# A change to a kernel

A Trainium2 kernel in raw Bass. Each change is traced through the code before it is run; then its result is given, and at the end why.

## The inputs

From the reference program:

~~~python
kernel_name = 'mk_perceiver_d1_seqx_r2_ca53b5'
~~~

The reference program's inputs, by name, type and shape:

~~~text
x: float32 [8, 64, 512]
ctx_1024: float32 [8, 1601, 512]
mask_BxS2_ik0: int32 [8, 1601]
L0_xattn_q_w: float32 [512, 512]
L0_xattn_q_b: float32 [512]
L0_xattn_k_w: float32 [512, 512]
L0_xattn_k_b: float32 [512]
L0_xattn_v_w: float32 [512, 512]
L0_xattn_v_b: float32 [512]
L0_attn_W_q: float32 [512, 512]
L0_ffn_gate_w: float32 [512, 8]
L0_ffn_gate_b: float32 [8]
L0_ffn_w1: float32 [8, 512, 2048]
L0_ffn_b1: float32 [8, 2048]
L0_ffn_w2: float32 [8, 2048, 512]
L0_ffn_b2: float32 [8, 512]
~~~

## The kernel

This version passes the check below. Parts that the changes do not touch are left out, as marked.

~~~python
from contextlib import ExitStack
import concourse.bass as bass
from concourse import mybir
ALU = mybir.AluOpType
ACT = mybir.ActivationFunctionType
AX = mybir.AxisListType
F32 = mybir.dt.float32
F32R = mybir.dt.float32r
BF16 = mybir.dt.bfloat16
I32 = mybir.dt.int32
U32 = mybir.dt.uint32
P = 128
BANK = 512
B, S, D = 8, 64, 512
T = B * S
TT = T // P
C = D // P
LK = 1601
HD = 32
HPC = P // HD
KT = -(-LK // P)
KP = KT * P
KC = 402
NKC = 4
LKP = KC * NKC
CC = KP // NKC
# ... lines 27 to 32 stand in the diff
def steps_of(last):
    steps = []
    for h in range(2):
        v = [("v", h, j) for j in range((KT + 1) // 2)]
        k = [] if h and last else [("k", 1 - h, j) for j in range(2 * NKC)]
# ... lines 38 to 51 left out
TPH = KT // 2 + 1
# ... lines 53 to 57 left out
    last = j - PTD if j >= PTD else max(m for m in range(NPT) if m % PTD == j) - NPT
    return last + 1 + PTD
def layer(nc, x, ctxT, mask, qwT, kwT, vwT, wqT, bias3, gate_w, gate_b, w1, b1, w2, b2, out):
    with ExitStack() as top:
        def sem(name):
            return top.enter_context(nc.semaphore(name))
        def sb(stack, name, shape, dt):
            return stack.enter_context(nc.sbuf_tensor(name, shape, dt))
        work = [top.enter_context(nc.psum_tensor(f"work{i}", [P, BANK], F32)) for i in range(4)]
        ptp = [top.enter_context(nc.psum_tensor(f"ptp{i}", [P, BANK], F32)) for i in range(3)]
        pv = top.enter_context(nc.psum_tensor("pv", [P, BANK], F32))
        ident = sb(top, "ident", [P, P], F32)
        ones = sb(top, "ones", [P, P], F32)
# ... lines 71 to 73 left out
        with ExitStack() as m:
            kw = [sb(m, f"kw_{n}", [P, C, D], F32R) for n in ("hi", "lo")]
            vw = [sb(m, f"vw_{n}", [P, C, D], F32R) for n in ("hi", "lo")]
            cx = [sb(m, f"cx_{n}", [P, C, KP], F32R) for n in ("hi", "lo")]
            kk = [sb(m, f"kk_{n}", [P, 2, LKP], F32R) for n in ("hi", "lo")]
# ... lines 79 to 81 left out
            qbd = [sb(m, f"qbd_{n}", [P, 2, 2, P], F32R) for n in ("hi", "lo")]
# ... lines 83 to 88 left out
            with ExitStack() as m2:
                vv = [sb(m2, f"vv_{n}", [P, KT, 2 * P], F32R) for n in ("hi", "lo")]
                pt = [sb(m2, f"pt_{n}", [P, PTD, 2, 2 * P], F32R) for n in ("hi", "lo")]
            xin = sb(m, "xin", [P, TT, D], F32)
            xnT = sb(m, "xnT", [P, C, T], F32)
            wraw = sb(m, "wraw", [P, C, D], F32)
            brow = sb(m, "brow", [3 * C, P], F32)
        with ExitStack() as m:
            xs = sb(m, "xs", [P, TT, D], F32)
# ... lines 98 to 104 stand in the diff
            logit = sb(m, "logit", [P, TT, E], F32)
# ... lines 106 to 127 stand in the diff
        consts = sem("constants_ready")
        chain = sem("vector_step")
        ln1 = sem("x_normalised")
        var_done, root_done = sem("variance_ready"), sem("root_ready")
        t_full = sem("pre_psum_full")
# ... lines 133 to 150 left out
        ld2 = [sem(f"late_load{i}") for i in range(6)]
        zeroed = sem("late_constants_ready")
        ob_done = sem("attention_bias_added")
        m_full, m_out = sem("mid_psum_full"), sem("mid_psum_copied")
        x_add, ln2 = sem("residual_added"), sem("residual_normalised")
# ... lines 156 to 161 stand in the diff
        w1_hi, w1_lo, w2_hi, w2_lo = sem("w1_hi"), sem("w1_lo"), sem("w2_hi"), sem("w2_lo")
        h_full, h_relu, h_hi, h_lo = sem("hidden_full"), sem("hidden_relu"), sem("hidden_hi"), sem("hidden_lo")
        p2_used = sem("w2_piece_used")
        y_out = sem("expert_output_added")
        stored = sem("output_stored")
        LASTB, LASTE = B - 1, E - 1
        yb = ptp + [pv]
        block = top.enter_context(nc.Block())
# ... lines 170 to 175 stand in the diff
            sp.dma_start(xin[:], x.rearrange("(t p) d -> p t d", p=P)).then_inc(ld_x, 16)
            sp.dma_start(brow[:], bias3).then_inc(ld_b, 16)
            sp.dma_start(wraw[:], qwT.rearrange("(c p) n -> p c n", p=P)).then_inc(ld_w[0], 16)
            def load_chunk(b, k, first=False):
                if not first:
                    own(sp, c_lo, NKC * b + k - 1)
                src = ctxT[b:b + 1] if isinstance(b, int) else ctxT[bass.ds(b, 1)]
                sp.dma_start(raw[:, k % 2], src[:, :, k * CC:(k + 1) * CC].rearrange(
                    "o (c p) n -> p (o c) n", p=P)).then_inc(ld_raw[k % 2], 16)
            def load_mask(b):
                src = mask[b:b + 1, :] if isinstance(b, int) else mask[bass.ds(b, 1), :]
                sp.dma_start(pr[:, 0, 0:LK].bitcast(I32), src.broadcast_to([P, LK])).then_inc(ld_mask, 16)
# ... lines 188 to 190 left out
            sp.wait_ge(t_full, 2 * C + 1)
            sp.dma_start(wraw[:], kwT.rearrange("(c p) n -> p c n", p=P)).then_inc(ld_w[1], 16)
            sp.wait_ge(w_lo, 1)
            sp.dma_start(wraw[:], vwT.rearrange("(c p) n -> p c n", p=P)).then_inc(ld_w[2], 16)
            load_chunk(0, 2)
            load_chunk(0, 3)
            with sp.Fori(0, LASTB) as b:
                for k in range(NKC):
                    load_chunk(b + 1, k)
                own(sp, pt_full, NPT * b + 3 * TPH)
                load_mask(b + 1)
            sp.wait_ge(att_over, 4)
            sp.dma_start(xs[:], x.rearrange("(t p) d -> p t d", p=P)).then_inc(ld2[0], 16)
# ... lines 204 to 245 stand in the diff
        def _(pool):
            pool.memset(ident[:], 0.0).then_inc(consts, 1)
            pool.memset(ones[:], 1.0).then_inc(consts, 1)
            pool.wait_ge(consts, 2)
            pool.affine_select(out=ident[:], in_=ident[:], compare_op=ALU.not_equal, fill=1.0, base=0,
                               pattern=[[-1, P]], channel_multiplier=1).then_inc(consts, 1)
# ... lines 252 to 255 left out
            def ctx_lo(b, k):
                own(pool, c_hi, NKC * b + k + 1)
                sl = slice(k * CC, (k + 1) * CC)
                pool.tensor_tensor(cx[1][:, :, sl], raw[:, k % 2], cx[0][:, :, sl].bitcast(F32),
                                   ALU.subtract).then_inc(c_lo, 1)
            for k in range(NKC):
                ctx_lo(0, k)
            with pool.Fori(1, B) as b:
                for k in range(NKC):
                    ctx_lo(b, k)
# ... lines 266 to 284 stand in the diff
                act.activation(dst, src, ACT.Copy).then_inc(signal, 1)
            def ctx_hi(b, k):
                act.wait_ge(ld_raw[k % 2], 16 * (2 * b + k // 2 + 1))
                copy(cx[0][:, :, k * CC:(k + 1) * CC], raw[:, k % 2], c_hi)
            def root(o):
# ... lines 290 to 294 left out
            for c in range(C):
                act.wait_ge(t_full, c + 1)
                copy(xnT[:, c], work[c][:], t_out)
# ... lines 298 to 300 left out
            for c in range(C):
                act.wait_ge(t_full, C + 2 + c)
                act.activation(qT[:, c], work[c][:], ACT.Identity, bias=biasT[:, c:c + 1]).then_inc(q_done, 1)
# ... lines 304 to 308 left out
            def key_hi(h, j, bank):
                k, m = j // 2, j % 2
                act.activation(kk[0][:, m, k * KC:(k + 1) * KC], work[bank][:, 0:KC], ACT.Identity,
                               bias=biasT[:, C + 2 * h + m:C + 2 * h + m + 1]).then_inc(kv_hi, 1)
# ... lines 313 to 325 left out
            def exponentials(b, r):
                act.wait_ge(nmx_done, 8 * b + r + 1)
                row = pr[:, r % 4, 0:LKP]
# ... lines 329 to 336 left out
            def body(b, last=False):
                for step in STEPS[last]:
# ... lines 339 to 345 left out
                    if kind == "w":
                        lo, hi = (0, TPH + 2) if a % 2 == 0 else (TPH + 2, 2 * TPH)
# ... lines 348 to 353 left out
            act.sem_inc(att_over, 1)
            act.wait_ge(att_over, 4)
            for c in range(C):
                act.activation(qT[:, c], qT[:, c], ACT.Identity,
                               bias=biasT[:, 2 * C + c:2 * C + c + 1]).then_inc(ob_done, 1)
            act.wait_ge(m_full, 5)
            copy(b1T[:], pv[:, 0:P], m_out)
            root(2)
            for t in range(TT):
                act.wait_ge(m_full, 6 + t)
                copy(hT[:, :, t * P:(t + 1) * P], yb[t][:].rearrange("p (c n) -> p c n", c=C), m_out)
            for c in range(C):
# ... lines 366 to 409 stand in the diff
            def products(dst, lhs, rhs, n=C):
                for c in range(n):
                    for i, j in PASSES:
                        last = pe.matmul(dst, lhs(i, c), rhs(j, c), start=(c == 0 and (i, j) == (0, 0)),
                                         stop=(c == n - 1 and (i, j) == (1, 0)))
                return last
            def plain(dst, lhs, rhs, n=C):
                for c in range(n):
                    last = pe.matmul(dst, lhs(c), rhs(c), start=(c == 0), stop=(c == n - 1))
                return last
# ... lines 420 to 426 left out
            pe.transpose(pv[:, 0:3 * C], brow[:], ident[0:3 * C, 0:3 * C]).then_inc(t_full, 1)
# ... lines 428 to 473 left out
            pe.sem_inc(pt_used, PTD)
            def turn(b, j):
                g, first = j // TPH, 2 * (j % TPH)
# ... lines 477 to 484 left out
            def weigh(b, j):
                g, first = j // TPH, 2 * (j % TPH)
# ... lines 487 to 496 left out
            def weighted(b, last, g):
                first, end = 2 * TPH * (g // 2), 2 * TPH * (g // 2 + 1)
# ... lines 499 to 515 left out
            pe.sem_inc(att_over, 1)
            pe.wait_ge(ob_done, C)
            for t in range(TT):
                for c in range(C):
                    last = pe.transpose(work[t][:, c * P:(c + 1) * P], qT[:, c, t * P:(t + 1) * P], ident[:])
                last.then_inc(m_full, 1)
            pe.wait_ge(ld2[4], 16)
            pe.transpose(pv[:, 0:P], b1r[:], ident[:]).then_inc(m_full, 1)
            def turn_tiles(k):
                for t in range(TT):
                    pe.wait_ge(ln2, k * TT + t + 1)
                    for c in range(C):
                        last = pe.transpose(yb[t][:, c * P:(c + 1) * P], hn[:, t, c * P:(c + 1) * P], ident[:])
                    last.then_inc(m_full, 1)
            pe.wait_ge(m_out, 1)
            turn_tiles(0)
            pe.wait_ge(m_out, 1 + TT)
            pe.wait_ge(ld2[1], 16)
            for m_ in range(C):
                plain(work[m_][:], lambda c: wq2[:, c, m_ * P:(m_ + 1) * P],
                      lambda c: hT[:, c]).then_inc(m_full, 1)
            pe.wait_ge(m_out, 1 + TT + C)
            for t in range(TT):
                plain(yb[t][:, 0:P], lambda c: hT[:, c, t * P:(t + 1) * P],
                      lambda c: gT[:, c, t * P:(t + 1) * P]).then_inc(m_full, 1)
            for t in range(TT):
                pe.wait_ge(pre_done, 2 * (t + 1))
                pe.matmul(work[t][:], pre[:, t], hn[:, t], start=True, stop=True).then_inc(m_full, 1)
            turn_tiles(1)
# ... lines 545 to 594 stand in the diff
            def step(ins):
                ins.then_inc(chain, 1)
                steps[0] += 1
            def join():
                dve.wait_ge(chain, steps[0])
            def layer_norm(src, dst, signal, o):
                st = stat[:, 0:24].rearrange("p (t s) -> p t s", t=TT)
                mv = stat[:, 24:32].rearrange("p (t s) -> p t s", t=TT)
                for t in range(TT):
                    step(dve.bn_stats(st[:, t], src[:, t]))
                join()
                for t in range(TT):
                    step(dve.bn_aggr(mv[:, t], st[:, t]))
                join()
                v, root, y, z = (stat[:, c:c + TT] for c in (40, 44, 32, 48))
                dve.tensor_scalar(v, mv[:, :, 1], EPS, None, ALU.add).then_inc(var_done, 1)
# ... lines 611 to 618 left out
                for t in range(TT):
                    dve.tensor_scalar(dst[:, t], src[:, t], mv[:, t, 0:1], stat[:, 32 + t:33 + t],
                                      ALU.subtract, ALU.mult).then_inc(signal, 1)
# ... lines 622 to 624 left out
            def convert_mask(b):
                dve.wait_ge(ld_mask, 16 * (b + 1))
                dve.tensor_scalar(negmask[:, 0:LK], pr[:, 0, 0:LK].bitcast(I32), 0.0, LOWEST,
                                  ALU.is_gt, ALU.mult).then_inc(mask_done, 1)
            join()
            convert_mask(0)
            for i, w in enumerate((kw, vw)):
                dve.wait_ge(w_hi, i + 1)
                dve.tensor_tensor(w[1][:], wraw[:], w[0][:].bitcast(F32), ALU.subtract).then_inc(w_lo, 1)
            def key_lo(h, j, bank):
                k, m = j // 2, j % 2
                sl = slice(k * KC, (k + 1) * KC)
                col = C + 2 * h + m
                dve.scalar_tensor_tensor(out=kk[1][:, m, sl], in0=work[bank][:, 0:KC],
                                         scalar=biasT[:, col:col + 1], in1=kk[0][:, m, sl].bitcast(F32),
                                         op0=ALU.add, op1=ALU.subtract).then_inc(w_free, 1)
            def query_blocks(b, h):
                def parts(a):
                    rows = slice(HD * a, HD * (a + 1))
                    cols = slice((a % 2) * S, (a % 2 + 1) * S)
                    tok = slice(b * S, (b + 1) * S) if isinstance(b, int) else bass.ds(b * S, S)
                    return qT[rows, 2 * h:2 * h + 2, tok], [q[rows, :, a // 2, cols] for q in qbd]
                for a in range(HPC):
                    src, (hi, lo) = parts(a)
                    dve.tensor_copy(hi, src).then_inc(qbd_done, 1)
                own(dve, qbd_done, (2 * b + h) * 2 * HPC + HPC)
                for a in range(HPC):
                    src, (hi, lo) = parts(a)
                    dve.tensor_tensor(lo, src, hi.bitcast(F32), ALU.subtract).then_inc(qbd_done, 1)
            def item(b, last, step):
# ... lines 655 to 661 left out
                elif kind == "v":
                    n = min(2, KT - 2 * k)
                    dve.tensor_tensor(vv[1][:, 2 * k:2 * k + n, :],
                                      bank[:, 0:n * 2 * P].rearrange("p (n d) -> p n d", n=n),
                                      vv[0][:, 2 * k:2 * k + n, :].bitcast(F32), ALU.subtract).then_inc(w_free, 1)
                elif kind == "s":
                    own(dve, w_full, count(b, last, step))
                    sl = slice(k * KC, (k + 1) * KC)
                    dve.tensor_tensor_reduce(pr[:, a % 4, sl], bank[:, 0:KC], negmask[:, sl], SCALE, LOWEST,
                                             ALU.add, ALU.max, smx[:, a, k:k + 1]).then_inc(w_free, 1)
                    if k == NKC - 1:
# ... lines 673 to 676 left out
                        dve.tensor_scalar(nmx[:, a:a + 1], nmx[:, a:a + 1], 1024.0, 1 / 1024.0,
                                          ALU.mult, ALU.mult).then_inc(nmx_done, 1)
# ... lines 679 to 681 left out
            def reciprocal(b, r):
# ... lines 683 to 685 left out
                dve.tensor_scalar(diag[:, r % 4], ident[:], rinv[:, r:r + 1], None, ALU.mult).then_inc(diag_done, 1)
            def pt_item(b, j):
                dve.wait_ge(pt_hi, NPT * b + j + 1)
                n = min(2, KT - 2 * (j % TPH))
                dve.tensor_tensor(pt[1][:, j % PTD, 0:n],
                                  ptp[j % PTD][:, 0:n * 2 * P].rearrange("p (n d) -> p n d", n=n),
                                  pt[0][:, j % PTD, 0:n].bitcast(F32), ALU.subtract).then_inc(pt_lo, 1)
            def group_out(b, last, g):
                dve.wait_ge(pt_used, NPT * b + TPH * (g + 1) + PTD)
                dve.wait_ge(w_free, count(b, last, ("r", g, 0)))
                for a in range(HPC):
                    rows, cols = slice(HD * a, HD * (a + 1)), slice(S * a, S * (a + 1))
# ... lines 698 to 700 left out
            def body(b, last=False):
                for step in STEPS[last]:
                    kind, a, j = step
                    if kind == "w":
                        lo, hi = (0, TPH + 2) if a % 2 == 0 else (TPH + 2, 2 * TPH)
# ... lines 706 to 725 left out
            dve.sem_inc(pt_lo, PTD)
            dve.sem_inc(pv_free, 1)
            dve.wait_ge(mask_done, 1)
            with dve.Fori(0, LASTB) as b:
# ... lines 730 to 733 left out
            dve.sem_inc(att_over, 1)
            dve.wait_ge(ld2[0], 16)
            for t in range(TT):
                dve.wait_ge(m_full, t + 1)
# ... lines 738 to 744 stand in the diff
                    r = slice(S * a, S * (a + 1))
                    dve.tensor_copy(pre[r, t, r], yb[t][r, r]).then_inc(pre_done, 1)
            for t in range(TT):
                dve.wait_ge(m_full, 18 + t)
# ... lines 749 to 763 stand in the diff
            join()
            for t in range(TT):
                step(dve.max_index(idx8[:, t], top8[:, t], logit[:, t]))
# ... lines 767 to 828 stand in the diff
    from concourse.bass_utils import run_bass_kernel_spmd
    def a(name):
        return np.asarray(inputs[name])
    ctxT = np.zeros((B, D, KP), np.float32)
    ctxT[:, :, :LK] = a("ctx_1024").transpose(0, 2, 1)
    arrays = {
        "x": a("x").reshape(T, D), "ctxT": ctxT, "mask": a("mask_BxS2_ik0"),
# ... lines 836 to 842 stand in the diff
    nc = bacc.Bacc("TRN2", target_bir_lowering=False, num_devices=1)
    args = [nc.dram_tensor(n, v.shape, mybir.dt.from_np(v.dtype), kind="ExternalInput").ap()
            for n, v in arrays.items()]
    out = nc.dram_tensor("out", (T, D), F32, kind="ExternalOutput").ap()
    layer(nc, *args, out)
    r = run_bass_kernel_spmd(nc, [arrays], core_ids=[0])
    return r.results[0]["out"].reshape(B, S, D)
~~~

## The check

Each version is built for the chip and then run in the instruction-level simulator with its race detector on. The run must end, and the outputs must be finite and agree with the reference within bounds. A version can fail by a data race, a semaphore race, a deadlock, NaN or inf, wrong values, a read of memory that it has not written, or a refusal by the build. The simulator fills memory that was never written with NaN and refuses most reads of bytes that still belong to an earlier tile. The race detector takes semaphore waits and drains, with what follows from them, as order. Queue order serves between TensorE's matmuls and transposes, except in the row-tile case below; on another engine it does not order a compute instruction's write after an earlier compute instruction's read, whatever the distance. It also counts as data races, when nothing orders them, two engines on one PSUM bank and 32-partition quadrant, reads included; two matmuls from different row tiles of one tiling mode into one bank and quadrant; and two Pool instructions in which different Q7 cores both read or both write the same 16 partitions, the cores being counted from each operand's start partition. A wait on an engine's compute instruction covers its earlier compute instructions. Most reads of SBUF or PSUM bytes last written under another tensor's name are refused, padding included.

## Change 1, to the kernel above

~~~diff
--- before.py
+++ after.py
@@ -27,6 +27,10 @@
 E, F = 8, 2048
 NP = F // 512
 FC = 4
+HB = FC // 2
+SLOTS = 256
+ST = SLOTS // P
+BLOCKS = T // SLOTS
 SCALE = float(HD) ** -0.5
 EPS = 1e-5
 LOWEST = -3.0e38
@@ -98,7 +102,7 @@
             hn = sb(m, "hn", [P, TT, D], F32)
             hT = sb(m, "hT", [P, C, T], F32)
             gw = sb(m, "gw", [P, C, E], F32)
-            gb = sb(m, "gb", [P, E], F32)
+            gb = sb(m, "gb", [P, TT, E], F32)
             b1r = sb(m, "b1r", [P, P], F32)
             b1T = sb(m, "b1T", [P, P], F32)
             b2s = sb(m, "b2s", [E, D], F32)
@@ -106,22 +110,37 @@
             top8 = sb(m, "top8", [P, TT, 8], F32)
             idx8 = sb(m, "idx8", [P, TT, 8], U32)
             idxf = sb(m, "idxf", [P, TT, 8], F32)
-            iota_e = sb(m, "iota_e", [P, E], F32)
+            iota_e = sb(m, "iota_e", [P, TT, E], F32)
+            iota_s = sb(m, "iota_s", [P, SLOTS], F32)
+            slot_id = sb(m, "slot_id", [P, BLOCKS, ST], F32)
+            before = sb(m, "before", [P, P], F32)
             wts = sb(m, "wts", [P, 4, TT], F32)
+            best = sb(m, "best", [P, 2, TT, E], F32)
+            chosen = sb(m, "chosen", [P, TT, E], F32)
+            place = sb(m, "place", [P, TT, BLOCKS * E], F32)
+            total = sb(m, "total", [P, 4], F32)
+            crowded = sb(m, "crowded", [P, 1], I32)
             cw = sb(m, "cw", [P, TT, E], F32)
             cw2 = sb(m, "cw2", [P, TT, E], F32)
             cwT = sb(m, "cwT", [E, T], F32)
-            pre = sb(m, "pre", [P, TT, P], F32)
-            xT = [sb(m, f"xT_{n}", [P, C, T], F32R) for n in ("hi", "lo")]
+            placeT = sb(m, "placeT", [E, T], F32)
+            place_e = sb(m, "place_e", [E, T], F32R)
+            ones_e = sb(m, "ones_e", [E, P], F32R)
+            xn = [sb(m, f"xn_{n}", [P, TT, D], F32R) for n in ("hi", "lo")]
             w1raw = sb(m, "w1raw", [P, 2, C, 512], F32)
             w2raw = sb(m, "w2raw", [P, 2, FC, D], F32)
             w1s = [sb(m, f"w1_{n}", [P, 2, C, 512], F32R) for n in ("hi", "lo")]
-            hf = sb(m, "hf", [P, 2, T], F32)
-            hs = [sb(m, f"h_{n}", [P, 2, FC, T], F32R) for n in ("hi", "lo")]
+            hf = sb(m, "hf", [P, FC, SLOTS], F32)
+            hs = [sb(m, f"h_{n}", [P, 2, FC, SLOTS], F32R) for n in ("hi", "lo")]
+            xg = [sb(m, f"xg_{n}", [P, C, SLOTS], F32R) for n in ("hi", "lo")]
+            pick = sb(m, "pick", [P, TT, SLOTS], F32R)
+            put = sb(m, "put", [P, ST, T], F32R)
+            ys = [sb(m, f"y_{n}", [P, ST, D], F32R) for n in ("hi", "lo")]
             with ExitStack() as m2:
                 w2s = [sb(m2, f"w2_{n}", [P, 2, FC, D], F32R) for n in ("hi", "lo")]
             wq2 = sb(m, "wq2", [P, C, D], F32)
             gT = sb(m, "gT", [P, C, T], F32)
+            pre = sb(m, "pre", [P, TT, P], F32)
         ld_x, ld_b, ld_w = sem("x_loaded"), sem("biases_loaded"), [sem(f"weight{i}_loaded") for i in range(3)]
         ld_raw = [sem(f"context_chunk_loaded{i}") for i in range(2)]
         ld_mask = sem("mask_loaded")
@@ -156,6 +175,12 @@
         pre_done = sem("self_scores_ready")
         gate_diff, gate_exp = sem("gate_difference"), sem("gate_exponential")
         x_hi, x_lo = sem("moe_input_hi"), sem("moe_input_lo")
+        chosen_done, place_done = sem("choice_ready"), sem("places_ready")
+        placeT_done, flag_done = sem("places_transposed"), sem("crowded_ready")
+        pick_done, xg_full, xg_hi, xg_lo = sem("pick_ready"), sem("gathered"), sem("gathered_hi"), sem("gathered_lo")
+        row_done, row_full, put_done = sem("expert_places_ready"), sem("places_broadcast"), sem("put_ready")
+        y_hi, y_lo, y_put = sem("output_hi"), sem("output_lo"), sem("output_scattered")
+        result_done = sem("result_ready")
         cw_done, cwT_done = sem("expert_weights_ready"), sem("expert_weights_transposed")
         ld_w1 = [sem(f"w1_loaded{i}") for i in range(2)]
         ld_w2 = [sem(f"w2_loaded{i}") for i in range(2)]
@@ -170,6 +195,11 @@
         def own(eng, sem, value):
             eng.wait_ge(sem, value)
             if not isinstance(value, int):
+                eng.nop(nofuse=True)
+        def overflow(eng, experts):
+            eng.wait_ge(flag_done, 1)
+            with eng.If(eng.value_load(crowded[0:1, 0:1], min_val=0, max_val=1) > 0):
+                experts(1)
                 eng.nop(nofuse=True)
         @block.sync
         def _(sp):
@@ -204,42 +234,38 @@
             sp.dma_start(b1r[:], b1.rearrange("e (k j) -> (e k) j", j=P)).then_inc(ld2[4], 16)
             sp.dma_start(wq2[:], wqT.rearrange("(c p) n -> p c n", p=P)).then_inc(ld2[1], 16)
             sp.dma_start(gw[:], gate_w.rearrange("(c p) n -> p c n", p=P)).then_inc(ld2[2], 16)
-            sp.dma_start(gb[:], gate_b.broadcast_to([P, E])).then_inc(ld2[3], 16)
+            sp.dma_start(gb[:], gate_b.broadcast_to([P, TT * E])).then_inc(ld2[3], 16)
             sp.dma_start(b2s[:], b2).then_inc(ld2[5], 16)
-            def load_w1(e, p, first=False):
-                s = p % 2
+            def load_w1(ph, e, p, first=False):
+                s, n = p % 2, e + E * ph
                 if not first:
-                    own(sp, w1_lo, NP * e + p - 1)
+                    own(sp, w1_lo, NP * n + p - 1)
                 src = w1[e:e + 1] if isinstance(e, int) else w1[bass.ds(e, 1)]
                 sp.dma_start(w1raw[:, s], src[:, :, p * 512:(p + 1) * 512].rearrange(
                     "o (c p) n -> p (o c) n", p=P)).then_inc(ld_w1[s], 16)
-            def load_w2(e, p, first=False):
-                s = p % 2
+            def load_w2(ph, e, p, first=False):
+                s, n = p % 2, e + E * ph
                 if not first:
-                    own(sp, w2_lo, NP * e + p - 1)
+                    own(sp, w2_lo, NP * n + p - 1)
                 src = w2[e:e + 1] if isinstance(e, int) else w2[bass.ds(e, 1)]
                 sp.dma_start(w2raw[:, s], src[:, p * 512:(p + 1) * 512, :].rearrange(
                     "o (c p) n -> p (o c) n", p=P)).then_inc(ld_w2[s], 16)
-            load_w1(0, 0, True)
-            load_w1(0, 1, True)
-            load_w2(0, 0, True)
-            load_w1(0, 2)
-            load_w2(0, 1, True)
-            load_w1(0, 3)
-            load_w2(0, 2)
-            load_w1(1, 0)
-            load_w2(0, 3)
-            def expert(e, last=False):
+            def expert(ph, e, fresh=False, last=False):
                 for p in range(NP):
                     if p < NP - 1:
-                        load_w1(e, p + 1)
+                        load_w1(ph, e, p + 1, fresh and p == 0)
                     elif not last:
-                        load_w1(e + 1, 0)
-                    load_w2(e, p)
-            with sp.Fori(1, LASTE) as e:
-                expert(e)
-            expert(LASTE, True)
-            sp.wait_ge(y_out, TT * (E + 1))
+                        load_w1(ph, e + 1, 0)
+                    load_w2(ph, e, p, fresh and p < 2)
+            def experts(ph):
+                load_w1(ph, 0, 0, ph == 0)
+                expert(ph, 0, ph == 0)
+                with sp.Fori(1, LASTE) as e:
+                    expert(ph, e)
+                expert(ph, LASTE, last=True)
+            experts(0)
+            overflow(sp, experts)
+            sp.wait_ge(result_done, 1)
             sp.dma_start(out.rearrange("(t p) d -> p t d", p=P), xs[:]).then_inc(stored, 16)
             sp.wait_ge(stored, 16)
         @block.gpsimd
@@ -266,19 +292,32 @@
             pool.wait_ge(c_lo, NKC * B)
             pool.sem_inc(att_over, 1)
             pool.wait_ge(att_over, 4)
-            pool.iota(iota_e[:], pattern=[[1, E]], base=0, channel_multiplier=0,
+            pool.memset(pre[:], 0.0).then_inc(zeroed, 1)
+            pool.iota(iota_e[:], pattern=[[0, TT], [1, E]], base=0, channel_multiplier=0,
                       allow_small_or_imprecise_dtypes=True).then_inc(zeroed, 1)
-            pool.memset(pre[:], 0.0).then_inc(zeroed, 1)
-            def expert(e, first=False):
+            pool.iota(iota_s[:], pattern=[[1, SLOTS]], base=1, channel_multiplier=0,
+                      allow_small_or_imprecise_dtypes=True).then_inc(zeroed, 1)
+            pool.iota(slot_id[:], pattern=[[SLOTS, BLOCKS], [P, ST]], base=1, channel_multiplier=1,
+                      allow_small_or_imprecise_dtypes=True).then_inc(zeroed, 1)
+            pool.affine_select(out=before[:], in_=ones[:], compare_op=ALU.is_gt, fill=0.0, base=0,
+                               pattern=[[1, P]], channel_multiplier=-1).then_inc(zeroed, 1)
+            for t in range(TT):
+                pool.wait_ge(x_hi, t + 1)
+                pool.tensor_tensor(xn[1][:, t], hn[:, t], xn[0][:, t].bitcast(F32), ALU.subtract).then_inc(x_lo, 1)
+            def expert(ph, e, fresh=False):
+                n = e + E * ph
                 for p in range(NP):
-                    if not (first and p < 2):
-                        own(pool, p2_used, NP * e + p - 1)
+                    if not (fresh and p < 2):
+                        own(pool, p2_used, NP * n + p - 1)
                     for f in range(FC):
-                        own(pool, h_relu, FC * (NP * e + p) + f + 1)
-                        pool.tensor_copy(hs[0][:, p % 2, f], hf[:, f % 2]).then_inc(h_hi, 1)
-            expert(0, True)
-            with pool.Fori(1, E) as e:
-                expert(e)
+                        own(pool, h_relu, FC * (NP * n + p) + f + 1)
+                        pool.tensor_copy(hs[0][:, p % 2, f], hf[:, f]).then_inc(h_hi, 1)
+            def experts(ph):
+                expert(ph, 0, ph == 0)
+                with pool.Fori(1, E) as e:
+                    expert(ph, e)
+            experts(0)
+            overflow(pool, experts)
         @block.scalar
         def _(act):
             def copy(dst, src, signal):
@@ -366,44 +405,71 @@
                 act.wait_ge(m_full, 10 + c)
                 copy(gT[:, c], work[c][:], m_out)
             root(3)
-            for t in range(TT):
-                act.wait_ge(m_full, 22 + t)
-                copy(hT[:, :, t * P:(t + 1) * P], yb[t][:].rearrange("p (c n) -> p c n", c=C), m_out)
-                copy(xT[0][:, :, t * P:(t + 1) * P], yb[t][:].rearrange("p (c n) -> p c n", c=C), x_hi)
+            def w1_part(ph, e, p, fresh=False):
+                s, n = p % 2, e + E * ph
+                act.wait_ge(ld_w1[s], 16 * (2 * n + p // 2 + 1))
+                if not fresh:
+                    act.wait_ge(h_full, HB * (NP * n + p - 1))
+                copy(w1s[0][:, s], w1raw[:, s], w1_hi)
+            def w2_part(ph, e, p, fresh=False):
+                s, n = p % 2, e + E * ph
+                act.wait_ge(ld_w2[s], 16 * (2 * n + p // 2 + 1))
+                if not fresh:
+                    act.wait_ge(p2_used, NP * n + p - 1)
+                copy(w2s[0][:, s], w2raw[:, s], w2_hi)
+            def gathered(n):
+                for i in range(2):
+                    act.wait_ge(xg_full, 2 * n + i + 1)
+                    copy(xg[0][:, 2 * i:2 * i + 2], work[2 + i][:].rearrange("p (c n) -> p c n", c=2), xg_hi)
+            def outputs(n):
+                act.wait_ge(p2_used, NP * (n + 1))
+                if not (isinstance(n, int) and n == 0):
+                    act.wait_ge(y_put, TT * n)
+                for i in range(ST):
+                    copy(ys[0][:, i], yb[i][:], y_hi)
+            def expert(ph, e, fresh=False, first=False, last=False):
+                n = e + E * ph
+                for p in range(NP):
+                    if p < NP - 1:
+                        w1_part(ph, e, p + 1, fresh and p == 0)
+                    elif not last:
+                        w1_part(ph, e + 1, 0)
+                    w2_part(ph, e, p, fresh and p < 2)
+                    for f in range(FC):
+                        c = FC * (NP * n + p) + f
+                        if f % 2 == 0:
+                            act.wait_ge(h_full, HB * (NP * n + p) + f // 2 + 1)
+                        if not (fresh and p == 0):
+                            act.wait_ge(h_lo, c - 3)
+                        col = 16 * e + FC * p + f
+                        bias = b1T[:, col:col + 1] if isinstance(e, int) else b1T[:, bass.ds(col, 1)]
+                        act.activation(hf[:, f], work[f // 2][:, (f % 2) * SLOTS:(f % 2 + 1) * SLOTS],
+                                       ACT.Relu, bias=bias).then_inc(h_relu, 1)
+                    if p == 0 and not first:
+                        outputs(n - 1)
+                if not last:
+                    gathered(n + 1)
+            def experts(ph):
+                if ph:
+                    w1_part(ph, 0, 0)
+                gathered(E * ph)
+                expert(ph, 0, ph == 0, first=True)
+                with act.Fori(1, LASTE) as e:
+                    expert(ph, e)
+                expert(ph, LASTE, last=True)
+                outputs(E * ph + LASTE)
+            w1_part(0, 0, 0, True)
+            for t in range(TT):
+                act.wait_ge(ln2, TT + t + 1)
+                copy(xn[0][:, t], hn[:, t], x_hi)
+                if t % 2:
+                    for u in (t - 1, t):
+                        act.wait_ge(m_full, 22 + u)
+                        copy(hT[:, :, u * P:(u + 1) * P], yb[u][:].rearrange("p (c n) -> p c n", c=C), m_out)
             act.wait_ge(gate_diff, 1)
             act.activation(wts[:, 1], wts[:, 0], ACT.Exp).then_inc(gate_exp, 1)
-            def w1_part(e, p, first=False):
-                s = p % 2
-                act.wait_ge(ld_w1[s], 16 * (2 * e + p // 2 + 1))
-                if not first:
-                    act.wait_ge(h_full, FC * (NP * e + p - 1))
-                copy(w1s[0][:, s], w1raw[:, s], w1_hi)
-            def w2_part(e, p, first=False):
-                s = p % 2
-                act.wait_ge(ld_w2[s], 16 * (2 * e + p // 2 + 1))
-                if not first:
-                    act.wait_ge(p2_used, NP * e + p - 1)
-                copy(w2s[0][:, s], w2raw[:, s], w2_hi)
-            def expert(e, first=False, last=False):
-                for p in range(NP):
-                    if p < NP - 1:
-                        w1_part(e, p + 1, first and p == 0)
-                    elif not last:
-                        w1_part(e + 1, 0)
-                    w2_part(e, p, first and p < 2)
-                    for f in range(FC):
-                        n = FC * (NP * e + p) + f
-                        act.wait_ge(h_full, n + 1)
-                        if not (first and p == 0 and f < 2):
-                            act.wait_ge(h_lo, n - 1)
-                        col = 16 * e + FC * p + f
-                        bias = b1T[:, col:col + 1] if isinstance(e, int) else b1T[:, bass.ds(col, 1)]
-                        act.activation(hf[:, f % 2], work[f][:], ACT.Relu, bias=bias).then_inc(h_relu, 1)
-            w1_part(0, 0, True)
-            expert(0, first=True)
-            with act.Fori(1, LASTE) as e:
-                expert(e)
-            expert(LASTE, last=True)
+            experts(0)
+            overflow(act, experts)
         @block.tensor
         def _(pe):
             PASSES = ((0, 0), (0, 1), (1, 0))
@@ -545,50 +611,114 @@
             pe.wait_ge(ld2[2], 16)
             for t in range(TT):
                 pe.wait_ge(m_out, 1 + TT + C + t + 1)
-                plain(work[t][:, 0:E], lambda c: hT[:, c, t * P:(t + 1) * P],
-                      lambda c: gw[:, c]).then_inc(m_full, 1)
-            pe.wait_ge(cw_done, TT)
-            for t in range(TT):
-                last = pe.transpose(work[0][0:E, t * P:(t + 1) * P], cw[:, t], ident[:])
+                last = plain(work[0][:, t * E:(t + 1) * E], lambda c: hT[:, c, t * P:(t + 1) * P],
+                             lambda c: gw[:, c])
             last.then_inc(m_full, 1)
-            pe.wait_ge(cwT_done, 1)
-            pe.wait_ge(ld2[5], 16)
-            pe.wait_ge(x_lo, TT)
-            for t in range(TT):
-                pe.matmul(yb[t][:], cwT[:, t * P:(t + 1) * P], b2s[:], start=True, stop=True).then_inc(m_full, 1)
-            def hidden(e, p, first=False):
+            pe.wait_ge(zeroed, 5)
+            pe.wait_ge(chosen_done, 1)
+            for t in range(TT):
+                for u in range(t + 1):
+                    last = pe.matmul(work[1][:, t * E:(t + 1) * E], (before if u == t else ones)[:], chosen[:, u],
+                                     start=(u == 0), stop=(u == t))
+            last.then_inc(m_full, 1)
+            for t in range(TT):
+                last = pe.matmul(yb[0][:, 0:E], ones[:], chosen[:, t],
+                                 start=(t == 0), stop=(t == TT - 1))
+            last.then_inc(m_full, 1)
+            def gather(n):
+                pe.wait_ge(pick_done, TT * (n + 1))
+                for c in range(C):
+                    dst = work[2 + c // 2][:, (c % 2) * SLOTS:(c % 2 + 1) * SLOTS]
+                    for t in range(TT):
+                        for i in range(2):
+                            last = pe.matmul(dst, xn[i][:, t, c * P:(c + 1) * P], pick[:, t],
+                                             start=(t == 0 and i == 0), stop=(t == TT - 1 and i == 1))
+                    if c % 2:
+                        last.then_inc(xg_full, 1)
+            def places(n):
+                pe.wait_ge(row_done, n + 1)
+                pe.matmul(yb[2][:], ones_e[:], place_e[:], start=True, stop=True).then_inc(row_full, 1)
+            def scatter(n):
+                pe.wait_ge(put_done, ST * (n + 1))
+                pe.wait_ge(y_lo, ST * (n + 1))
+                for t in range(TT):
+                    if t >= 2:
+                        pe.wait_ge(y_out, TT * (n + 1) + t - 1)
+                    for st in range(ST):
+                        for i in range(2):
+                            last = pe.matmul(yb[2 + t % 2][:], put[:, st, t * P:(t + 1) * P], ys[i][:, st],
+                                             start=(st == 0 and i == 0), stop=(st == ST - 1 and i == 1))
+                    last.then_inc(y_put, 1)
+            def hidden(n, p, fresh=False):
                 s = p % 2
-                pe.wait_ge(w1_lo, NP * e + p + 1)
+                pe.wait_ge(w1_lo, NP * n + p + 1)
+                if p == 0:
+                    pe.wait_ge(xg_lo, 2 * (n + 1))
                 for f in range(FC):
-                    n = FC * (NP * e + p) + f
-                    if not first:
-                        pe.wait_ge(h_relu, n - 3)
-                    products(work[f][:], lambda i, c: w1s[i][:, s, c, f * P:(f + 1) * P],
-                             lambda i, c: xT[i][:, c]).then_inc(h_full, 1)
-            def second(e, p):
+                    if f % 2 == 0 and not fresh:
+                        pe.wait_ge(h_relu, FC * (NP * n + p) + f - 2)
+                    last = products(work[f // 2][:, (f % 2) * SLOTS:(f % 2 + 1) * SLOTS],
+                             lambda i, c: w1s[i][:, s, c, f * P:(f + 1) * P],
+                             lambda i, c: xg[i][:, c])
+                    if f % 2:
+                        last.then_inc(h_full, 1)
+            def second(n, p):
                 s = p % 2
-                pe.wait_ge(w2_lo, NP * e + p + 1)
+                pe.wait_ge(w2_lo, NP * n + p + 1)
                 if p == 0:
-                    pe.wait_ge(y_out, TT * (e + 1))
+                    if isinstance(n, int) and n == 0:
+                        pe.wait_ge(y_out, TT)
+                    else:
+                        pe.wait_ge(y_lo, ST * n)
                 for f in range(FC):
-                    pe.wait_ge(h_lo, FC * (NP * e + p) + f + 1)
-                    for t in range(TT):
+                    pe.wait_ge(h_lo, FC * (NP * n + p) + f + 1)
+                    for st in range(ST):
                         for i, k in PASSES:
-                            last = pe.matmul(yb[t][:], hs[i][:, s, f, t * P:(t + 1) * P], w2s[k][:, s, f],
+                            last = pe.matmul(yb[st][:], hs[i][:, s, f, st * P:(st + 1) * P], w2s[k][:, s, f],
                                              start=(p == 0 and f == 0 and (i, k) == (0, 0)),
                                              stop=(p == NP - 1 and f == FC - 1 and (i, k) == (1, 0)))
                 last.then_inc(p2_used, 1)
-            def expert(e, last=False):
+            def biases():
+                pe.wait_ge(cwT_done, 1)
+                pe.wait_ge(ld2[5], 16)
+                for t in range(TT):
+                    pe.matmul(yb[t][:], cwT[:, t * P:(t + 1) * P], b2s[:], start=True, stop=True).then_inc(m_full, 1)
+            def turn_rows():
+                for t in range(TT):
+                    last = pe.transpose(yb[2][0:E, t * P:(t + 1) * P], place[:, t, 0:E], ident[:])
+                last.then_inc(m_full, 1)
+                pe.wait_ge(cw_done, 1)
+                for t in range(TT):
+                    last = pe.transpose(yb[3][0:E, t * P:(t + 1) * P], cw[:, t], ident[:])
+                last.then_inc(m_full, 1)
+            def expert(n, first=False, last=False):
                 for p in range(NP):
+                    if p == 2 and not last:
+                        gather(n + 1)
+                    if p == 2:
+                        places(n)
                     if p < NP - 1:
-                        hidden(e, p + 1)
+                        hidden(n, p + 1)
                     elif not last:
-                        hidden(e + 1, 0)
-                    second(e, p)
-            hidden(0, 0, True)
-            with pe.Fori(0, LASTE) as e:
-                expert(e)
-            expert(LASTE, True)
+                        hidden(n + 1, 0)
+                    if p == 0 and isinstance(n, int) and n == 0:
+                        biases()
+                    second(n, p)
+                    if p == 0 and not first:
+                        scatter(n - 1)
+            def experts(ph):
+                gather(E * ph)
+                hidden(E * ph, 0, ph == 0)
+                if ph == 0:
+                    turn_rows()
+                expert(E * ph, first=True)
+                with pe.Fori(1, LASTE) as e:
+                    expert(e + E * ph)
+                expert(E * ph + LASTE, last=True)
+                scatter(E * ph + LASTE)
+            pe.wait_ge(x_lo, TT)
+            experts(0)
+            overflow(pe, experts)
         @block.vector
         def _(dve):
             steps = [0]
@@ -738,7 +868,7 @@
                 step(dve.tensor_tensor(xs[:, t], xs[:, t], work[t][:], ALU.add))
             join()
             layer_norm(xs, hn, ln2, 2)
-            dve.wait_ge(zeroed, 2)
+            dve.wait_ge(zeroed, 5)
             for t in range(TT):
                 dve.wait_ge(m_full, 14 + t)
                 for a in range(2):
@@ -749,15 +879,10 @@
                 step(dve.tensor_tensor(xs[:, t], xs[:, t], work[t][:], ALU.add))
             join()
             layer_norm(xs, hn, ln2, 3)
-            for t in range(TT):
-                dve.wait_ge(x_hi, t + 1)
-                cols = slice(t * P, (t + 1) * P)
-                dve.tensor_tensor(xT[1][:, :, cols], yb[t][:].rearrange("p (c n) -> p c n", c=C),
-                                  xT[0][:, :, cols].bitcast(F32), ALU.subtract).then_inc(x_lo, 1)
             dve.wait_ge(ld2[3], 16)
-            for t in range(TT):
-                dve.wait_ge(m_full, 26 + t)
-                step(dve.tensor_tensor(logit[:, t], work[t][:, 0:E], gb[:], ALU.add))
+            dve.wait_ge(m_full, 26)
+            dve.tensor_copy(ones_e[:], ones[0:E, :]).then_inc(placeT_done, 1)
+            step(dve.tensor_tensor(logit[:], work[0][:, 0:TT * E].rearrange("p (t e) -> p t e", t=TT), gb[:], ALU.add))
             join()
             for t in range(TT):
                 step(dve.max(top8[:, t], logit[:, t]))
@@ -767,62 +892,124 @@
             dve.tensor_tensor(wts[:, 0], top8[:, :, 1], top8[:, :, 0], ALU.subtract).then_inc(gate_diff, 1)
             join()
             step(dve.tensor_copy(idxf[:], idx8[:]))
+            join()
+            for k in range(2):
+                step(dve.tensor_tensor(best[:, k], iota_e[:], idxf[:, :, k:k + 1].broadcast_to([P, TT, E]),
+                                       ALU.is_equal))
+            join()
+            dve.tensor_tensor(chosen[:], best[:, 0], best[:, 1], ALU.add).then_inc(chosen_done, 1)
+            dve.wait_ge(m_full, 27)
+            dve.wait_ge(chosen_done, 1)
+            dve.scalar_tensor_tensor(out=place[:, :, 0:E], in0=work[1][:, 0:TT * E].rearrange("p (t e) -> p t e", t=TT),
+                                     scalar=1.0, in1=chosen[:], op0=ALU.add, op1=ALU.mult).then_inc(place_done, 1)
+            dve.wait_ge(place_done, 1)
+            def picks(n):
+                for t in range(TT):
+                    col = place[:, t, n:n + 1] if isinstance(n, int) else place[:, t, bass.ds(n, 1)]
+                    dve.tensor_scalar(pick[:, t], iota_s[:], col, None, ALU.is_equal).then_inc(pick_done, 1)
+            def gathered(n):
+                for i in range(2):
+                    dve.wait_ge(xg_hi, 2 * n + i + 1)
+                    dve.tensor_tensor(xg[1][:, 2 * i:2 * i + 2], work[2 + i][:].rearrange("p (c n) -> p c n", c=2),
+                                      xg[0][:, 2 * i:2 * i + 2].bitcast(F32), ALU.subtract).then_inc(xg_lo, 1)
+            def row(n, e):
+                mine = ident[0:E, e:e + 1] if isinstance(e, int) else ident[0:E, bass.ds(e, 1)]
+                dve.tensor_scalar(place_e[:], placeT[:], mine, None, ALU.mult).then_inc(row_done, 1)
+            def puts(ph, n):
+                dve.wait_ge(row_full, n + 1)
+                for st in range(ST):
+                    dve.tensor_scalar(put[:, st], yb[2][:], slot_id[:, ph, st:st + 1], None,
+                                      ALU.is_equal).then_inc(put_done, 1)
+            def outputs(n):
+                for i in range(ST):
+                    dve.wait_ge(y_hi, ST * n + i + 1)
+                    dve.tensor_tensor(ys[1][:, i], yb[i][:], ys[0][:, i].bitcast(F32), ALU.subtract).then_inc(y_lo, 1)
+            def add_outputs(n, e):
+                dve.wait_ge(y_out, TT * (n + 1))
+                for t in range(TT):
+                    dve.wait_ge(y_put, TT * n + t + 1)
+                    col = cw[:, t, e:e + 1] if isinstance(e, int) else cw[:, t, bass.ds(e, 1)]
+                    dve.scalar_tensor_tensor(out=xs[:, t], in0=yb[2 + t % 2][:], scalar=col, in1=xs[:, t],
+                                             op0=ALU.mult, op1=ALU.add).then_inc(y_out, 1)
+            def w1_part(n, p):
+                s = p % 2
+                dve.wait_ge(w1_hi, NP * n + p + 1)
+                dve.tensor_tensor(w1s[1][:, s], w1raw[:, s], w1s[0][:, s].bitcast(F32),
+                                  ALU.subtract).then_inc(w1_lo, 1)
+            def w2_part(n, p):
+                s = p % 2
+                dve.wait_ge(w2_hi, NP * n + p + 1)
+                dve.tensor_tensor(w2s[1][:, s], w2raw[:, s], w2s[0][:, s].bitcast(F32),
+                                  ALU.subtract).then_inc(w2_lo, 1)
+            def biases():
+                for t in range(TT):
+                    dve.wait_ge(m_full, 31 + t)
+                    dve.tensor_tensor(xs[:, t], xs[:, t], yb[t][:], ALU.add).then_inc(y_out, 1)
+            def expert(ph, e, first=False, last=False):
+                n = e + E * ph
+                for p in range(NP):
+                    if p < NP - 1:
+                        w1_part(n, p + 1)
+                    elif not last:
+                        w1_part(n + 1, 0)
+                    w2_part(n, p)
+                    for f in range(FC):
+                        c = FC * (NP * n + p) + f
+                        dve.wait_ge(h_hi, c + 1)
+                        dve.tensor_tensor(hs[1][:, p % 2, f], hf[:, f], hs[0][:, p % 2, f].bitcast(F32),
+                                          ALU.subtract).then_inc(h_lo, 1)
+                    if p == 0 and not first:
+                        outputs(n - 1)
+                        add_outputs(n - 1, e - 1)
+                    if p == 0 and isinstance(n, int) and n == 0:
+                        biases()
+                    if p == 1:
+                        row(n, e)
+                        if not last:
+                            picks(n + 1)
+                    if p == 2:
+                        puts(ph, n)
+                if not last:
+                    gathered(n + 1)
+            def experts(ph):
+                if ph:
+                    w1_part(E * ph, 0)
+                    picks(E * ph)
+                    gathered(E * ph)
+                expert(ph, 0, first=True)
+                with dve.Fori(1, LASTE) as e:
+                    expert(ph, e)
+                expert(ph, LASTE, last=True)
+                outputs(E * ph + LASTE)
+                add_outputs(E * ph + LASTE, LASTE)
+                dve.wait_ge(y_out, TT * (E * (ph + 1) + 1))
+            w1_part(0, 0)
+            picks(0)
             dve.wait_ge(gate_exp, 1)
             step(dve.tensor_scalar(wts[:, 0], wts[:, 1], 1.0, None, ALU.add))
+            step(dve.tensor_scalar(place[:, :, E:2 * E], place[:, :, 0:E], -float(SLOTS), None, ALU.add))
             join()
             step(dve.reciprocal(wts[:, 2], wts[:, 0]))
             join()
             step(dve.tensor_tensor(wts[:, 3], wts[:, 1], wts[:, 2], ALU.mult))
-            join()
-            for t in range(TT):
-                for k, dst in ((0, cw), (1, cw2)):
-                    step(dve.tensor_scalar(dst[:, t], iota_e[:], idxf[:, t, k:k + 1], wts[:, 2 + k, t:t + 1],
-                                           ALU.is_equal, ALU.mult))
-            join()
-            for t in range(TT):
-                dve.tensor_tensor(cw[:, t], cw[:, t], cw2[:, t], ALU.add).then_inc(cw_done, 1)
+            gathered(0)
+            dve.wait_ge(m_full, 28)
+            step(dve.tensor_reduce(total[:, 0:1], yb[0][:, 0:E], AX.X, ALU.max))
+            join()
+            for k, dst in ((0, cw), (1, cw2)):
+                step(dve.tensor_tensor(dst[:], best[:, k], wts[:, 2 + k].rearrange("p (t o) -> p t o", o=1)
+                                       .broadcast_to([P, TT, E]), ALU.mult))
+            join()
+            dve.tensor_tensor(cw[:], cw[:], cw2[:], ALU.add).then_inc(cw_done, 1)
+            dve.tensor_scalar(crowded[:], total[:, 0:1], float(SLOTS), None, ALU.is_gt).then_inc(flag_done, 1)
+            dve.wait_ge(m_full, 29)
+            step(dve.tensor_copy(placeT[:], yb[2][0:E, :]))
             dve.wait_ge(m_full, 30)
-            dve.tensor_copy(cwT[:], work[0][0:E, :]).then_inc(cwT_done, 1)
-            for t in range(TT):
-                dve.wait_ge(m_full, 31 + t)
-                dve.tensor_tensor(xs[:, t], xs[:, t], yb[t][:], ALU.add).then_inc(y_out, 1)
-            def w1_part(e, p):
-                s = p % 2
-                dve.wait_ge(w1_hi, NP * e + p + 1)
-                dve.tensor_tensor(w1s[1][:, s], w1raw[:, s], w1s[0][:, s].bitcast(F32),
-                                  ALU.subtract).then_inc(w1_lo, 1)
-            def w2_part(e, p):
-                s = p % 2
-                dve.wait_ge(w2_hi, NP * e + p + 1)
-                dve.tensor_tensor(w2s[1][:, s], w2raw[:, s], w2s[0][:, s].bitcast(F32),
-                                  ALU.subtract).then_inc(w2_lo, 1)
-            def add_expert(e):
-                dve.wait_ge(p2_used, NP * (e + 1))
-                dve.wait_ge(y_out, TT * (e + 1))
-                for t in range(TT):
-                    col = cw[:, t, e:e + 1] if isinstance(e, int) else cw[:, t, bass.ds(e, 1)]
-                    dve.scalar_tensor_tensor(out=xs[:, t], in0=yb[t][:], scalar=col, in1=xs[:, t],
-                                             op0=ALU.mult, op1=ALU.add).then_inc(y_out, 1)
-            def expert(e, first=False, last=False):
-                for p in range(NP):
-                    if p < NP - 1:
-                        w1_part(e, p + 1)
-                    elif not last:
-                        w1_part(e + 1, 0)
-                    w2_part(e, p)
-                    for f in range(FC):
-                        n = FC * (NP * e + p) + f
-                        dve.wait_ge(h_hi, n + 1)
-                        dve.tensor_tensor(hs[1][:, p % 2, f], hf[:, f % 2], hs[0][:, p % 2, f].bitcast(F32),
-                                          ALU.subtract).then_inc(h_lo, 1)
-                    if p == 0 and not first:
-                        add_expert(e - 1)
-            w1_part(0, 0)
-            expert(0, first=True)
-            with dve.Fori(1, LASTE) as e:
-                expert(e)
-            expert(LASTE, last=True)
-            add_expert(LASTE)
+            dve.tensor_copy(cwT[:], yb[3][0:E, :]).then_inc(cwT_done, 1)
+            join()
+            experts(0)
+            overflow(dve, experts)
+            dve.sem_inc(result_done, 1)
 def kernel(**inputs):
     import numpy as np
     import concourse.bacc as bacc
@@ -836,7 +1023,7 @@
         "qwT": a("L0_xattn_q_w").T, "kwT": a("L0_xattn_k_w").T, "vwT": a("L0_xattn_v_w").T,
         "wqT": a("L0_attn_W_q").T,
         "bias3": np.concatenate([a("L0_xattn_q_b"), a("L0_xattn_k_b"), a("L0_xattn_v_b")]).reshape(3 * C, P),
-        "gate_w": a("L0_ffn_gate_w"), "gate_b": a("L0_ffn_gate_b").reshape(1, E),
+        "gate_w": a("L0_ffn_gate_w"), "gate_b": np.tile(a("L0_ffn_gate_b"), TT).reshape(1, TT * E),
         "w1": a("L0_ffn_w1"), "b1": a("L0_ffn_b1"), "w2": a("L0_ffn_w2"), "b2": a("L0_ffn_b2"),
     }
     arrays = {f"in_{n}": np.ascontiguousarray(v) for n, v in arrays.items()}
~~~

### Trace

1. Hunks in order.
- Constants: HB=2, SLOTS=256, ST=2, BLOCKS=2.
- SBUF: `gb`, `iota_e` become [P,TT,E]; new place, pick, put, `xn`, `xg`, `ys` tiles; `hf` and `hs` reshaped; `xT` removed; `pre` moves after `m2`.
- Semaphores: one per new stage, plus `result_done` and `flag_done`. `overflow` adds an `If` on `crowded`.
- SP: loads indexed n=e+8·ph; output waits `result_done`.
- Pool: five `zeroed` increments, `xn` low part, `hs` high part.
- Act: `xn` high part, `gathered`, `outputs`, relu from half banks.
- PE: gate into `work[0]`, places into `work[1]`, totals into `yb[0]`, gather, places, scatter.
- DVE: routing, `picks`, `puts`, weighted add.
- Host: `gate_b` tiled to [1,32].

2. Space, in bytes per partition. `xs`, `hn`, `hT` 24576; gate, bias and b2 tiles 3328; routing tiles up to `cw2` about 3200; `cwT`, `placeT`, `place_e`, `ones_e` 6656; `xn` 16384; raws 32768; `w1s` 32768; `hf` 4096; `hs` 16384; `xg` 8192; `pick` and `put` 8192; `ys` 8192; `w2s` 32768. The sum is about 197500 against about 212800. The outer tiles are partly left out; `ident` and `ones` take 1024 and a [P,C,T] `qT` would take 8192. About 6 KB would remain, so no overflow shows.

3. Does `pre` clash with `w2s`, whose bytes it now shares? `wq2`, `gT`, `pre` cover the first 18 KB of the 32 KB. PE reads `pre` for m_full 18..21. Act writes `w2s[0]` only after its waits on m_full 22..25, and DVE writes `w2s[1]` after `w2_hi`. Each slot is written whole under its own name before `w2_lo` releases PE. Closed.

4. Counts of m_full: `turn_tiles(1)` gives 22–25, gate 26, places 27, totals 28, place transpose 29, `cw` transpose 30, biases 31–34. DVE waits 26, 27, 28, 29, 30, 31+t. They agree. `zeroed` reaches 5 by memset, three iotas and `affine_select`; both waiters ask 5.

5. Routing values. `affine_select` keeps 1 where i−p>0, so `before[p,i]` counts earlier tokens; `ones` serves earlier tiles. `place=(count+1)*chosen` is 1-based, 0 if unchosen. `iota_s` has base 1; `slot_id` is 1+256b+128st+p. Phase 1 picks use columns 8..15, place−256, and its puts use the raw place with b=1, slots 257..512. T=512 bounds any expert. Empty slots gather zeros, so they are finite.

6. DVE reads after writes: `best` after `join()`, `chosen` after `chosen_done`, place after `place_done`; `total`, `wts[:,2]`, `wts[:,3]` and `placeT` after joins. The VectorE page of the Trainium skill warns that queue order alone leaves such reads stale; each has a semaphore here. `ones_e` is signalled on `placeT_done`, never waited; PE's `row_done` wait is on a later DVE instruction and covers it.

7. Gather and hidden. gather(0) waits pick_done 4 and follows x_lo 4. Two column groups share bank `work[2]`, but the first ends before the second's `start`, so, by the PSUM page, cleared bits do no harm. Act copies `work[2]` at xg_full 1; DVE follows at xg_hi 1 while Act takes `work[3]`: different banks. hidden(0,0) waits xg_lo 2, later than DVE's read of `work[0]` and `work[1]`.

8. Can `xg` be overwritten early? gather(n+1) at p=2 precedes hidden(n,3), so `xg_full` does not cover that reader. Act reaches gathered(n+1) only after relu (n,3), f=2, with h_full ≥ 2(4n+3)+2, so every hidden(n,3) product has ended. `work[2:4]` readers are covered by xg_lo ≥ 2(n+1) in hidden(n,0). Closed.

9. Half-bank reuse: hidden(0,1) f=0 waits h_relu 2, f=2 waits 4. `work[0]` has been read for f=0,1 and `work[1]` for f=2,3. `hf[f]` waits h_lo c−3, the read of c−4; `h_lo` follows Pool's `h_hi` too. `hs` slot p%2 waits p2_used 4n+p−1, through second(n,p−2). `w1s` waits h_full 2(4n+p−1), likewise right.

10. Output path, n=1. second(1,0) waits y_lo 2, so `yb[0]`, `yb[1]` have been read by both engines. Act's outputs(0) waits p2_used 4. scatter(0), after second(1,0), waits put_done 2 and y_lo 2; t=2 waits y_out 5, t=3 waits 6. y_out stands at 4 after biases, so these are the reads of `yb[2]` and `yb[3]`. add_outputs waits y_out 4, then y_put 1..4, so each `xs` reread is ordered. outputs(1) waits y_put 4 before rewriting `ys`.

11. places(n) rewrites `yb[2]` after row_done n+1, later on DVE than add_outputs(n−1). `place_e` is rewritten after row_full n; `put` after all of y_put 4n; `pick` after xg_hi of the preceding gather. Closed.

12. Cycle hunt, expert n. PE p=0: hidden(n,1), second(n,0), scatter(n−1). DVE p=0: both weight parts, h_lo (n,0), then outputs and adds; none needs scatter before h_lo. Act's outputs(n−1) needs second(n−1,3), issued after hidden(n,0), whose xg_lo comes from the end of expert n−1. PE p=2 needs picks(n+1) and row(n), which DVE gives at p=1. hidden(n,3) needs w1_lo from DVE p=2, whose Act part needs only hidden(n,1). No cycle. At n=0 biases sit after hidden(0,1) in PE and after h_lo (0,0) in DVE; second(0,0) waits y_out 4. The start also unwinds: Act's early `w1_part`, DVE's `picks(0)`, PE's gather, `turn_rows`.

13. SP: load_w1(0,0,2) waits w1_lo 1; load_w2(0,0,2) waits w2_lo 1; phase 1 starts at w1_lo 31. Each slot has its own semaphore with one load in flight. The output DMA follows `result_done`, which DVE raises after its own y_out 36 (or 68) wait, so `xs` is finished.

14. Operand legality: F32R meets F32R in gather, places and scatter; fp32 meets fp32 for `before` and `chosen`. Pool touches only SBUF. Each DVE instruction has one PSUM tensor. `dma_start(gb[:], gate_b.broadcast_to([P, TT * E]))` pairs [128,4,8] with [128,32]. Counts are equal, 32 per partition; does the builder ask equal shapes? The Trainium skill does not say, and no printed line decides it. It stays a doubt.

15. Weighing. No race, cycle or wrong index was found. The doubts are the `gb` DMA shape and builder handling of loops inside `If`. The riskiest new access is the overwrite of `xg`, closed by `act.wait_ge(h_full, HB * (NP * n + p) + f // 2 + 1)` at p=3. The forecast is a pass; a build refusal is the next likeliest result.

Verdict before the run: it passes the check (chance of passing: 68 in 100).

### Result

The version passed the check.

## Why change 1 passed

A near version failed with a data race:

~~~text
PsumBankConflict: PSUM bank conflict (core 0): DVE READ(work1) and the earlier PE WRITE(work1) both use PSUM bank 1, partitions 0-31, and nothing orders them: the earlier instruction is PE instruction #7092 and engine DVE is only synchronized with PE instructions through #7088.
Prior Instruction I-4666 :  PE Matmult out=[dt.float32@work1_set+32:[[512, 128], [1, 8]]] in=[dt.float32@chosen_set+24:[[32, 128], [1, 8]], dt.float32@ones_set:[[128, 128], [1, 128]]] start_tensor_calc=False stop_tensor_calc=True tile_size=(128, 128) tile_position=(0, 0)  update:S[mid_psum_full]++1
[cut]
~~~

From that version to this one (the hunks that bear on the fault; 4 others are left out):

~~~diff
--- before.py
+++ after.py
@@ -621,5 +623,5 @@
             last.then_inc(m_full, 1)
             for t in range(TT):
-                last = pe.matmul(work[1][:, TT * E:(TT + 1) * E], ones[:], chosen[:, t],
+                last = pe.matmul(yb[0][:, 0:E], ones[:], chosen[:, t],
                                  start=(t == 0), stop=(t == TT - 1))
             last.then_inc(m_full, 1)
@@ -991,5 +995,5 @@
             gathered(0)
             dve.wait_ge(m_full, 28)
-            step(dve.tensor_reduce(total[:, 0:1], work[1][:, TT * E:(TT + 1) * E], AX.X, ALU.max))
+            step(dve.tensor_reduce(total[:, 0:1], yb[0][:, 0:E], AX.X, ALU.max))
             join()
             for k, dst in ((0, cw), (1, cw2)):
~~~

The easiest place to break is the totals beside the expert places. `dve.wait_ge(m_full, 27)` releases DVE to read `work[1]` in the `scalar_tensor_tensor` that forms `place`, and PE goes straight on to the totals without waiting for DVE.

In the near version the totals went to `work[1][:, TT * E:(TT + 1) * E]`. The message's PE write is `work1_set+32`, from `chosen_set+24`, updating `mid_psum_full`: the t=3 totals matmul, #7092. DVE is ordered only through #7088; the four after it, #7089 to #7092, are the four totals matmuls. The DVE reader is not named; likely it is the `place` read, since the totals read already waits 28. Disjoint columns do not help: the rule, in the check and the PSUM page, is bank and 32-partition quadrant.

Here the totals use `yb[0][:, 0:E]`, another bank. Act's last `hT` copies from `yb` precede it, because the gate loop waits m_out 13 (1+4+4+4). DVE reads the totals after `dve.wait_ge(m_full, 28)`, and `biases()` rewrites `yb[0]` only after `cwT_done`, a later DVE instruction. `work[1]` is next written in hidden(0,0), after xg_lo 2, later on DVE than the `place` read.

On a chip. No chip run of this version is shown, and a pass in the simulator leaves that open.

The trace in hindsight. The forecast was right. Step 7 came nearest: xg_lo 2 guards the next writes of `work[0]` and `work[1]`. No step tests the totals matmuls against the `place` read; step 4 only matches counts, so the separating bank goes unargued.
Step 12, "needs only hidden(n,1)": Act's `w1_part` also waits `ld_w1[s]`; no cycle follows.
Step 14, "Each DVE instruction has one PSUM tensor": at most one; `picks` has none.
Step 2's `qT` size rested on left-out lines. The pass settles that the build accepts the `gb` load and the loops inside `If`, and that the space fits; whether the overflow branch ran is not shown.

To carry over. When several small matmul results are packed into one PSUM bank, check that no later write to that bank and quadrant can run while another engine reads an earlier result: disjoint columns do not separate them.
